# A change to a kernel

A Trainium2 kernel in raw Bass. Each change is traced through the code before it is run; then its result is given, and at the end why.

## The inputs

From the reference program:

~~~python
kernel_name = 'mk_prb_d1_jaxref_r8_286d53'
~~~

The reference program's inputs, by name, type and shape:

~~~text
L0_attn_hidden_states: float32 [2, 1024, 256]
L0_attn_Wq: float32 [256, 2048]
L0_attn_Wk: float32 [256, 512]
L0_attn_Wv: float32 [256, 512]
L0_attn_Wo: float32 [2048, 256]
L0_ffn_Wg: float32 [256, 8]
L0_ffn_w1: float32 [8, 256, 1024]
L0_ffn_w2: float32 [8, 1024, 256]
~~~

## The kernel

This version passes the check below. Parts that the changes do not touch are left out, as marked.

~~~python
import numpy as np
import concourse.bass as bass
from concourse import mybir
from contextlib import ExitStack
F32 = mybir.dt.float32
BF16 = mybir.dt.bfloat16
I32 = mybir.dt.int32
ALU = mybir.AluOpType
ACT = mybir.ActivationFunctionType
AX = mybir.AxisListType
P = 128
B, N, HID = 2, 1024, 256
H, KV, D = 16, 4, 128
GROUPS = H // KV
HD = GROUPS * D
KC = HID // P
CH = N // P
TILES = B * CH
TOK = B * N
QKV = HD + 2 * D
FF, E, TOP_K = 1024, 8, 2
FC = FF // P
CAP = -(-5 * TOK * TOP_K // (4 * E))
ST = CAP // P
SLOTS = E * CAP
HALF = CAP // 2
EPS = 1e-5
GATE_NORM = 16.0
SCALE = float(D) ** -0.5
BIG = 1e30
MID = D // 2 - 1
START = 1
EXP_AND_LN = 6
FAR = 8192.0
C_ID, C_CUM, C_STRICT, C_ONES, C_MIN = (P * i for i in range(5))
C_COS = 5 * P
C_SIN = C_COS + CH * (D // 2)
C_NSIN = C_SIN + CH * (D // 2)
C_RANK = C_NSIN + CH * (D // 2)
C_BASE = C_RANK + E
C_ALL = C_BASE + E
# ... lines 42 to 61 left out
    def __init__(self, eng, sem, base):
        self.eng, self.sem, self.base, self.n = eng, sem, base, 0
    def __call__(self, ins):
        self.n += 1
        ins.then_inc(self.sem, 1)
        self.eng.wait_ge(self.sem, self.base + self.n)
def build(nc, x, wq, wkv, wo, wg, w1, w2, const, constb, out):
    ctx = ExitStack()
    with ctx:
        def sb(name, shape, dt=F32):
            return ctx.enter_context(nc.sbuf_tensor(name, shape, dt))
        def sem(name):
            return ctx.enter_context(nc.semaphore(name))
        xdisp = nc.dram_tensor("xdisp", [SLOTS, HID], F32).ap()
        ydisp = nc.dram_tensor("ydisp", [SLOTS, HID], F32).ap()
        acc = sb("acc", [P, TILES, HID])
# ... lines 78 to 85 left out
        gate = sb("gate", [P, TOP_K, TILES])
        slot_in = sb("slot_in", [P, TOP_K, TILES], I32)
        slot_out = sb("slot_out", [P, TOP_K, TILES], I32)
        ARENA = 21900
        arena = sb("arena", [P, ARENA])
        at = [0]
        def take(n):
            at[0] += n
            assert at[0] <= ARENA, at[0]
            return arena[:, at[0] - n:at[0]]
        psS = ctx.enter_context(nc.psum_tensor("psS", [P, 2, 1024], F32))
        psR = ctx.enter_context(nc.psum_tensor("psR", [P, 3, 512], F32))
        psO = ctx.enter_context(nc.psum_tensor("psO", [P, 512], F32))
# ... lines 99 to 134 left out
        with nc.Block() as block:
            @block.sync
            def _(sp):
                sp.dma_start(acc[:, :, :], x.rearrange("(t p) d -> p t d", p=P)).then_inc(s_x, 16)
                sp.dma_start(cst[:, :], const).then_inc(s_cst, 16)
                sp.dma_start(cstb[:, :], constb).then_inc(s_cst, 16)
                sp.dma_start(wg_sb[:, :, :], wg).then_inc(s_wg, 16)
                sp.wait_ge(s_zero, 1)
                for e in range(SLOTS * HID // (P * 1024)):
                    rows = P * 1024 // HID
                    sp.dma_start(xdisp[e * rows:(e + 1) * rows, :].rearrange("(p r) d -> p (r d)", p=P),
                                 zero).then_inc(s_zfill, 16)
                sp.dma_start(wq_sb[:, :, :, :], wq).then_inc(s_wqkv, 16)
                sp.dma_start(wkv_sb[:, :, :, :], wkv).then_inc(s_wqkv, 16)
                sp.dma_start(wo_sb[:, :, :, :], wo).then_inc(s_wo, 16)
            @block.gpsimd
            def _(pool):
                pool.memset(zero, 0.0).then_inc(s_zero, 1)
                pool.wait_ge(s_slots, 1)
                pool.wait_ge(s_xn, 1)
                pool.wait_ge(s_zfill, 16 * (SLOTS * HID // (P * 1024)))
                for k in range(TOP_K):
                    for t in range(TILES):
                        pool.indirect_dma_start(
                            out=xdisp, out_offset=bass.IndirectOffsetOnAxis(ap=slot_in[:, k, t:t + 1], axis=0),
                            in_=xn[:, t, :], in_offset=None, bounds_check=SLOTS - 1,
                            oob_is_err=False).then_inc(s_scat, 16)
                pool.wait_ge(s_scat, 16 * TOP_K * TILES)
            @block.scalar
            def _(act):
                act.wait_ge(s_cen, 1)
                act.activation(xn[:, :, :], work, ACT.Square).then_inc(s_sq, 1)
                act.wait_ge(s_var, 1)
                act.activation(stat[:, 3, :], stat[:, 2, :], ACT.Sqrt).then_inc(s_std, 1)
                for i in range(TILES // 2):
                    act.wait_ge(s_tr, i + 1)
                    act.activation(xnT[:, :, 2 * i * P:2 * (i + 1) * P],
                                   psR[:, i % 2, :].rearrange("p (k t) -> p k t", k=KC), ACT.Copy).then_inc(s_xnT, 1)
                act.wait_ge(s_dl, 1)
                act.activation(small[1], small[0], ACT.Exp).then_inc(s_pe, 1)
            @block.tensor
            def _(pe):
                pe.wait_ge(s_cst, 32)
                pe.wait_ge(s_xn, 1)
                for i in range(TILES // 2):
                    if i >= 2:
                        pe.wait_ge(s_xnT, i - 1)
                    for k in range(KC):
                        for t in range(2):
                            last = pe.transpose(psR[:, i % 2, (k * 2 + t) * P:(k * 2 + t + 1) * P],
                                                xn[:, 2 * i + t, k * P:(k + 1) * P], ident)
                    last.then_inc(s_tr, 1)
                pe.wait_ge(s_xnT, TILES // 2)
                pe.wait_ge(s_wg, 16)
                for t in range(TILES):
                    for k in range(KC):
                        last = pe.matmul(psM[:, t * E:(t + 1) * E], xnT[:, k, t * P:(t + 1) * P], wg_sb[:, k, :],
                                         start=k == 0, stop=k == KC - 1)
                last.then_inc(s_lg, 1)
                pe.wait_ge(s_mask, 1)
                picked = small[5].rearrange("p t e -> p (t e)")
                pe.matmul(psM[:, 256:256 + TILES * E], cst[:, C_STRICT:C_STRICT + P], picked, start=True, stop=True)
                pe.matmul(psM[:, 384:384 + TILES * E], cst[:, C_ONES:C_ONES + P], picked, start=True, stop=True)\
                  .then_inc(s_pos, 1)
            @block.vector
            def _(dve):
                ch = Chain(dve, s_a, 0)
                def wide(v, n=HID):
                    return v.unsqueeze(2).broadcast_to([P, TILES, n])
                dve.wait_ge(s_x, 16)
                ch(dve.tensor_reduce(stat[:, 0, :], acc[:, :, :], AX.X, ALU.add))
                ch(dve.tensor_scalar(stat[:, 1, :], stat[:, 0, :], 1.0 / HID, None, ALU.mult))
                dve.tensor_tensor(work, acc[:, :, :], wide(stat[:, 1, :]), ALU.subtract).then_inc(s_cen, 1)
                dve.wait_ge(s_sq, 1)
                ch(dve.tensor_reduce(stat[:, 4, :], xn[:, :, :], AX.X, ALU.add))
                dve.tensor_scalar(stat[:, 2, :], stat[:, 4, :], 1.0 / HID, EPS, ALU.mult, ALU.add).then_inc(s_var, 1)
                dve.wait_ge(s_std, 1)
                ch(dve.reciprocal(stat[:, 5, :], stat[:, 3, :]))
                dve.tensor_tensor(xn[:, :, :], work, wide(stat[:, 5, :]), ALU.mult).then_inc(s_xn, 1)
                lg, lg2, eq, oh1, oh2, dl, pexp, slot, kept, tmp = (small[i] for i in (2, 3, 4, 6, 7, 0, 1, 8, 9, 10))
                m1, t1, m2, t2, den, r, e2 = (rt[:, i, :] for i in range(7))
# ... lines 216 to 228 left out
                ch(dve.tensor_tensor(oh2, tmp, wide(t2, E), ALU.is_equal))
                dve.tensor_tensor(small[5], oh1, oh2, ALU.add).then_inc(s_mask, 1)
                dve.wait_ge(s_pe, 1)
                ch(dve.tensor_reduce(den, pexp, AX.X, ALU.add))
# ... lines 233 to 279 left out
        XT = 3
        YT = 3
        XD_DEPS = 1
        xd_v = xdisp.rearrange("(e t p) d -> e p t d", e=E, p=P)
        yd_v = ydisp.rearrange("(e t p) d -> e p t d", e=E, p=P)
        with nc.Block() as block:
            @block.sync
            def _(sp):
                for s in range(2):
                    sp.dma_start(xd[:, s, :, :], xd_v[s]).then_inc(s_xd[s], 16)
                    sp.dma_start(w1_sb[:, s, :, :], w1[s]).then_inc(s_w1[s], 16)
                    sp.dma_start(w2_sb[:, s, :, :], w2[s]).then_inc(s_w2[s], 16)
                with sp.Fori(1, E // 2) as i:
                    for s in range(2):
                        e = 2 * i + s
                        sp.wait_ge(s_y, (e - 1) * YT)
                        sp.dma_start(xd[:, s, :, :], xd_v[bass.ds(e, 1)]).then_inc(s_xd[s], 16)
                        sp.dma_start(w1_sb[:, s, :, :], w1[bass.ds(e, 1)]).then_inc(s_w1[s], 16)
                        sp.dma_start(w2_sb[:, s, :, :], w2[bass.ds(e, 1)]).then_inc(s_w2[s], 16)
            @block.tensor
            def _(pe):
                with pe.Fori(0, E // 2) as i:
                    for s in range(2):
                        e = 2 * i + s
                        pe.wait_ge(s_xd[s], 16 * i + 16)
                        for j in range(XT):
                            pe.wait_ge(s_xdT, START + e * XT + max(j - 1, 0))
                            for t in range(2 * j, min(2 * j + 2, ST)):
                                for k in range(KC):
                                    last = pe.transpose(psR[:, j % 2, ((t % 2) * KC + k) * P:((t % 2) * KC + k + 1) * P],
                                                        xd[:, s, t, k * P:(k + 1) * P], ident)
                            last.then_inc(s_xt, 1)
                        pe.wait_ge(s_xdT, START + (e + 1) * XT)
                        pe.wait_ge(s_w1[s], 16 * i + 16)
                        for f in range(FC):
                            pe.wait_ge(s_hT, START + e * FC + max(f - 1, 0))
                            for n in range(2):
                                for k in range(KC):
                                    last = pe.matmul(psS[:, f % 2, n * 512:n * 512 + HALF],
                                                     w1_sb[:, s, k, f * P:(f + 1) * P],
                                                     xdT[:, k, n * HALF:(n + 1) * HALF],
                                                     start=k == 0, stop=k == KC - 1)
                            last.then_inc(s_h, 1)
                        pe.wait_ge(s_hT, START + (e + 1) * FC)
                        pe.wait_ge(s_w2[s], 16 * i + 16)
                        for j in range(YT):
                            pe.wait_ge(s_yd, START + e * YT + max(j - 1, 0))
                            bank = (psM, psO)[j % 2]
                            for t in range(2 * j, min(2 * j + 2, ST)):
                                for f in range(FC):
                                    last = pe.matmul(bank[:, (t % 2) * HID:(t % 2 + 1) * HID],
                                                     hT[:, f, t * P:(t + 1) * P], w2_sb[:, s, f, :],
                                                     start=f == 0, stop=f == FC - 1)
                            last.then_inc(s_y, 1)
            @block.vector
            def _(dve):
                dve.sem_inc(s_xdT, START)
                dve.sem_inc(s_hT, START)
                with dve.Fori(0, E // 2) as i:
                    for s in range(2):
                        e = 2 * i + s
                        for j in range(XT):
                            nt = min(2, ST - 2 * j)
                            dve.wait_ge(s_xt, e * XT + j + 1)
                            dve.tensor_copy(
                                xdT[:, :, 2 * j * P:(2 * j + nt) * P].rearrange("p k (t n) -> p t k n", n=P),
                                psR[:, j % 2, 0:nt * KC * P].rearrange("p (t k n) -> p t k n", k=KC, n=P))\
                               .then_inc(s_xdT, 1)
                        for f in range(FC):
                            dve.wait_ge(s_h, e * FC + f + 1)
                            dve.tensor_scalar(hT[:, f, :].rearrange("p (n c) -> p n c", n=2),
                                              psS[:, f % 2, :].rearrange("p (n c) -> p n c", n=2)[:, :, 0:HALF],
                                              0.0, None, ALU.max).then_inc(s_hT, 1)
            @block.scalar
            def _(act):
                act.sem_inc(s_yd, START)
                act.sem_inc(s_ys, START)
                with act.Fori(0, E // 2) as i:
                    for s in range(2):
                        e = 2 * i + s
                        act.wait_ge(s_ys, START + 16 * e)
                        for j in range(YT):
                            nt = min(2, ST - 2 * j)
                            act.wait_ge(s_y, e * YT + j + 1)
                            act.activation(yd[:, 2 * j:2 * j + nt, :],
                                           (psM, psO[:, :])[j % 2][:, 0:nt * HID].rearrange("p (t d) -> p t d", t=nt),
                                           ACT.Copy).then_inc(s_yd, 1)
                        act.wait_ge(s_yd, START + (e + 1) * YT)
                        act.dma_start(yd_v[bass.ds(e, 1)], yd).then_inc(s_ys, 16)
                act.wait_ge(s_ys, START + 16 * E)
        at[0] = 0
# ... lines 371 to 391 left out
        v_first = take(2 * D).rearrange("p (c d) -> p c d", d=D)
        qdT = take(2 * HD).rearrange("p (s n) -> p s n", s=2)
        kdT = take(P)
        kd = take(P)
        am = take(2 * HD).rearrange("p (s n) -> p s n", s=2)
        state = take(2 * D).rearrange("p (s n) -> p s n", s=2)
        state_sum = take(D)
        state_raw = take(D)
        prob = take(2 * N).rearrange("p (s n) -> p s n", s=2)
        hmx = take(GROUPS * 2)
        hden = take(GROUPS * 2)
        hrec = take(GROUPS * 2)
        pT = take(2 * CH * 2 * P).rearrange("p (s c h q) -> p s c h q", s=2, c=CH, h=2)
        oT = take(HD)
        GT = TILES // (B * KV)
        rows = take(TOP_K * GT * HID).rearrange("p (k t d) -> p k t d", k=TOP_K, t=GT)
        row_slot = sb("row_slot", [P, TOP_K, GT], I32)
        row_gate = take(TOP_K * GT).rearrange("p (k t) -> p k t", k=TOP_K)
        cos = cst[:, C_COS:C_SIN].rearrange("p (c d) -> p c d", c=CH)
        sin = cst[:, C_SIN:C_NSIN].rearrange("p (c d) -> p c d", c=CH)
        nsin = cst[:, C_NSIN:C_RANK].rearrange("p (c d) -> p c d", c=CH)
        xst_ready = sem("xst_ready")
        max_ready = sem("max_ready")
        k_copied = sem("k_copied")
        q_copied = sem("q_copied")
        v_ready = sem("v_ready")
        kln_ready = sem("kln_ready")
        den_ready = sem("den_ready")
        klog_ready = sem("klog_ready")
        rden_ready = sem("rden_ready")
        soft_ready = sem("soft_ready")
# ... lines 423 to 442 left out
        oT_ready = sem("oT_ready")
        acc_done = sem("acc_done")
        slot_ready = sem("slot_ready")
        rows_asked = sem("rows_asked")
        gathered = sem("gathered")
        row_gate_ready = sem("row_gate_ready")
        rows_added = sem("rows_added")
        act_own = sem("act_own")
        pool_own = sem("pool_own")
        dve_own = sem("dve_own")
        def turn_list(p):
            return [(what, p) for what in ("cum", "qrot", "krot", "qsoft", "ksoft")]
        def linear_list(p):
            return [("att", p)] + [("kd", p), ("outer", p)] * (p % CH < CH - 1)
        BANKS = 3
        before = [("q", 0), ("kv", 0)] + turn_list(0) + linear_list(0) + [("q", 1), ("kv", 1)]
        turns = []
        def probs_list(c, h):
            return [("pa", (c - 4) * GROUPS + h)] * (c >= 4) + [("pd", c * GROUPS + h)]
# ... lines 462 to 471 left out
        READ_BY = {"q": (q_copied, CH), "kv": (v_ready, CH), "cum": (dec_ready, CH), "qrot": (qT_ready, CH),
# ... lines 473 to 475 left out
        def nth(p):
            return p - p // CH
        def place(key):
            return R0 + turns.index(key) if key in turns else before.index(key)
        def bank(*key):
            return psR[:, (place(key) - R0) % BANKS, :]
        def filled(eng, g, *key):
            eng.wait_ge(rfill, START + g * RT + place(key) + 1)
        def keys_of(c):
            return kT_first if c % CH == 0 else kT
        def values_of(p):
            return v_first[:, p % CH, :] if p % CH < 2 else v_sb[:, p % CH, :]
        with nc.Block() as block:
            @block.tensor
            def _(pe):
                def begin(g, *key):
# ... lines 492 to 499 left out
                    for (what, i), groups_ago in last:
                        read, times = READ_BY[what]
                        count = (nth(i) if what in ("kd", "outer") else i) + 1 - groups_ago * times
                        pe.wait_ge(read, START + g * times + max(count, 0))
                    return bank(*key)
                def project(g, p):
                    head = (g + p // CH) & (KV - 1)
                    pe.wait_ge(xst_ready, START + g * CH + p + 1)
                    r = begin(g, "q", p)
                    for k in range(KC):
                        last = pe.matmul(r, xst[:, p % 2, k, :], wq_sb[:, bass.ds(head, 1), k, :],
                                         start=k == 0, stop=k == KC - 1)
                    last.then_inc(rfill, 1)
                    r = begin(g, "kv", p)
                    for k in range(KC):
                        last = pe.matmul(r[:, 0:2 * D], xst[:, p % 2, k, :], wkv_sb[:, bass.ds(head, 1), k, :],
                                         start=k == 0, stop=k == KC - 1)
                    last.then_inc(rfill, 1)
                def sum_decays(g, p):
                    u = g * CH + p
                    pe.wait_ge(klog_ready, START + u + 1)
                    r = begin(g, "cum", p)
                    pe.matmul(r[:, 0:P], klog, cum, start=True, stop=True).then_inc(rfill, 1)
                def turn_rotated(g, p):
                    u = g * CH + p
                    pe.wait_ge(rot_ready, START + u + 1)
                    r = begin(g, "qrot", p)
                    for h in range(GROUPS):
                        last = pe.transpose(r[:, h * P:(h + 1) * P], qk_rot[:, h, :], ident)
                    last.then_inc(rfill, 1)
                    r = begin(g, "krot", p)
                    pe.transpose(r[:, 0:P], qk_rot[:, GROUPS, :], ident).then_inc(rfill, 1)
                def turn_soft(g, p):
                    u = g * CH + p
                    pe.wait_ge(soft_ready, START + u + 1)
                    r = begin(g, "qsoft", p)
                    for h in range(GROUPS):
                        last = pe.transpose(r[:, h * P:(h + 1) * P], qk_soft[:, h, :], ident)
                    last.then_inc(rfill, 1)
                    r = begin(g, "ksoft", p)
                    pe.transpose(r[:, 0:P], qk_soft[:, GROUPS, :], ident).then_inc(rfill, 1)
                def linear(g, p):
                    u = g * CH + p
                    pe.wait_ge(kdT_ready, START + u + 1)
                    pe.wait_ge(qdT_ready, START + u + 1)
                    pe.wait_ge(v_ready, START + u + 1)
                    r = begin(g, "att", p)
                    pe.matmul(r, kdT, qdT[:, p % 2, :], start=True, stop=True).then_inc(rfill, 1)
                    if p % CH < CH - 1:
                        r = begin(g, "kd", p)
                        pe.transpose(r[:, 0:P], kdT, ident).then_inc(rfill, 1)
                def outer(g, p):
                    if p % CH < CH - 1:
                        u = g * CH + p
                        pe.wait_ge(kd_ready, START + g * (CH - 1) + nth(p) + 1)
                        r = begin(g, "outer", p)
                        pe.matmul(r[:, 0:D], kd, values_of(p), start=True, stop=True).then_inc(rfill, 1)
                def score(g, c, h):
                    n = c * GROUPS + h
                    if h == 0:
                        pe.wait_ge(qT_ready, START + g * CH + c + 1)
                        pe.wait_ge(kT_ready, START + g * CH + c + 1)
                        if c == 1:
                            pe.wait_ge(first_moved, START + 2 * g + 2)
                    if n >= 2:
                        pe.wait_ge(exped, START + g * CH * GROUPS + n - 1)
                    keys = (c % CH + 1) * P
                    q, k = qT[:, c % 2, h * P:(h + 1) * P], keys_of(c)
                    for k0 in range(0, keys - P, 512):
                        k1 = min(k0 + 512, keys - P)
                        pe.matmul(psS[:, h % 2, k0:k1], q, k[:, k0:k1], start=True, stop=True)
                    own = psS[:, h % 2, keys - P:keys]
                    pe.matmul(own, q, k[:, keys - P:keys], start=True, stop=False)
                    pe.matmul(own, identb, causalb, start=False, stop=True).then_inc(scored, 1)
                def turn_probs(g, c, h):
                    n = c * GROUPS + h
                    pe.wait_ge(scaled, START + g * CH * GROUPS + n + 1)
                    k0 = 0
                    if c >= 4:
                        r = begin(g, "pa", n - 4 * GROUPS)
                        for kb in range(4):
                            last = pe.transpose(r[:, kb * P:(kb + 1) * P], prob[:, h % 2, kb * P:(kb + 1) * P], ident)
                        last.then_inc(rfill, 1)
                        k0 = 4
                    r = begin(g, "pd", n)
                    for kb in range(k0, c + 1):
                        last = pe.transpose(r[:, (kb - k0) * P:(kb - k0 + 1) * P],
                                            prob[:, h % 2, kb * P:(kb + 1) * P], ident)
                    last.then_inc(rfill, 1)
                def weigh(g, c, j):
                    u = g * CH + c
                    cols = slice(j * 2 * P, (j + 1) * 2 * P)
                    if j == 0:
                        pe.wait_ge(oT_ready, START + u)
                    if c:
                        pe.wait_ge(state_ready, START + g * (CH - 1) + c)
                        pe.matmul(psO[:, cols], state[:, c % 2, :], qdT[:, c % 2, cols], start=True, stop=False)
                    if c >= 4:
                        pe.wait_ge(pT_act, START + g * 4 * GROUPS + (c - 4) * GROUPS + 2 * j + 2)
                    pe.wait_ge(pT_dve, START + u * GROUPS + 2 * j + 2)
                    for kb in range(c + 1):
                        last = pe.matmul(psO[:, cols], values_of(0) if c == 0 else v_sb[:, kb, :],
                                         pT[:, j, kb, :, :].rearrange("p h q -> p (h q)"),
                                         start=c == 0, stop=kb == c)
                    last.then_inc(pv_done, 1)
                def outputs(g, c):
                    pe.wait_ge(oT_ready, START + g * CH + c + 1)
                    r = begin(g, "out", c)
                    for h in range(GROUPS):
                        last = pe.matmul(r[:, 0:HID], oT[:, h * P:(h + 1) * P],
                                         wo_sb[:, bass.ds(g & (KV - 1), 1), h, :],
                                         start=h == 0, stop=h == GROUPS - 1)
                    last.then_inc(rfill, 1)
# ... lines 613 to 622 left out
                project(0, 1)
                score(0, 0, 0)
                score(0, 0, 1)
                with pe.Fori(0, B * KV) as g:
                    for c in range(CH):
                        sum_decays(g, c + 1)
                        if c:
                            score(g, c, 1)
                            weigh(g, c - 1, 1)
                        turn_probs(g, c, 0)
                        turn_rotated(g, c + 1)
                        score(g, c, 2)
                        turn_soft(g, c + 1)
                        if c:
                            outputs(g, c - 1)
                        turn_probs(g, c, 1)
                        linear(g, c + 1)
                        score(g, c, 3)
                        weigh(g, c, 0)
                        project(g, c + 2)
                        turn_probs(g, c, 2)
                        outer(g, c + 1)
                        score(g, c + 1, 0)
                        turn_probs(g, c, 3)
                    score(g, CH, 1)
                    weigh(g, CH - 1, 1)
                    outputs(g, CH - 1)
            @block.scalar
            def _(act):
                def read_qkv(g, p):
                    filled(act, g, "q", p)
                    act.wait_ge(rot_ready, START + g * CH + p)
                    act.wait_ge(klog_ready, START + g * CH + p)
# ... lines 656 to 663 left out
                    act.activation(values_of(p), bank("kv", p)[:, D:2 * D], ACT.Copy).then_inc(v_ready, 1)
                def soften(g, p, heads):
                    u = g * CH + p
                    act.wait_ge(soft_ready, START + u)
                    act.wait_ge(max_ready, START + u + 1)
                    for h in heads:
                        last = act.activation(qk_exp[:, h, :], qk_sb[:, h, :], ACT.Exp,
                                              bias=nmx[:, h:h + 1], accum_out=den[:, h:h + 1])
                    last.then_inc(den_ready, 1)
                def log_sigmoid(own, g, p):
                    act.wait_ge(k_copied, START + g * CH + p + 1)
                    own(act.activation(kabs, qk_sb[:, GROUPS, :], ACT.Abs))
                    own(act.activation(kex, kabs, ACT.Exp, scale=-1.0))
                    act.activation(kln, kex, ACT.Ln, bias=1.0).then_inc(kln_ready, 1)
                def decays(own, g, p):
                    u = g * CH + p
                    filled(act, g, "cum", p)
                    G, e = bank("cum", p), edge[:, p % 2, :]
                    act.wait_ge(raw_ready, START + g * (CH - 1) + max(nth(p) - 1, 0))
                    if p > 1:
                        act.wait_ge(state_ready, START + g * (CH - 1) + p - 2)
                    act.activation(e[:, 0:1], G[:, MID:MID + 1], ACT.Copy)
                    own(act.activation(e[:, 1:2], G[:, MID:MID + 1], ACT.Copy, scale=-1.0))
                    act.activation(e[:, 2:3], G[:, MID:MID + 1], ACT.Exp)
                    act.activation(e[:, 3:4], G[:, P - 1:P], ACT.Exp, bias=e[:, 1:2])
                    act.wait_ge(qdT_ready, START + u)
                    act.wait_ge(kdT_ready, START + u)
                    act.activation(dec_n, G[:, 0:P], ACT.Exp, scale=-1.0, bias=e[:, 0:1])
                    act.activation(dec_p, G[:, 0:P], ACT.Exp, bias=e[:, 1:2]).then_inc(dec_ready, 1)
                def rotated(g, p):
                    filled(act, g, "qrot", p)
                    act.wait_ge(scored, START + GROUPS * (g * CH + max(p - 1, 0)))
                    act.activation(qT[:, p % 2, :], bank("qrot", p), ACT.Copy, scale=SCALE).then_inc(qT_ready, 1)
                    filled(act, g, "krot", p)
                    if p == CH:
                        act.wait_ge(first_moved, START + 2 * g + 2)
                    dst = kT_first if p % CH == 0 else kT[:, p * P:(p + 1) * P]
                    act.activation(dst, bank("krot", p)[:, 0:P], ACT.Copy).then_inc(kT_ready, 1)
                def exps(g, c, h):
                    n = c * GROUPS + h
                    keys = (c % CH + 1) * P
                    act.wait_ge(hmax_ready, START + g * CH * GROUPS + n + 1)
                    if n >= 2:
                        filled(act, g, "pd", n - 2)
                    i = (c % 2) * GROUPS + h
                    act.activation(prob[:, h % 2, 0:keys], psS[:, h % 2, 0:keys], ACT.Exp, bias=hmx[:, i:i + 1],
                                   accum_out=hden[:, i:i + 1]).then_inc(exped, 1)
                def columns(g, c, h):
                    if c >= 4:
                        n = (c - 4) * GROUPS + h
                        filled(act, g, "pa", n)
                        act.wait_ge(pv_done, START + 2 * (g * CH + c - 1) + h // 2 + 1)
                        act.activation(pT[:, h // 2, 0:4, h % 2, :], bank("pa", n).rearrange("p (k q) -> p k q", k=4),
                                       ACT.Copy).then_inc(pT_act, 1)
                def turned_keys(g, p):
                    if p % CH < CH - 1:
                        filled(act, g, "kd", p)
                        act.activation(kd, bank("kd", p)[:, 0:P], ACT.Copy).then_inc(kd_ready, 1)
                def read_out(g, c):
                    act.wait_ge(pv_done, START + 2 * (g * CH + c + 1))
                    act.activation(oT, psO[:, :], ACT.Copy).then_inc(oT_ready, 1)
# ... lines 725 to 731 left out
                for p in range(2):
                    read_qkv(0, p)
                    log_sigmoid(own, 0, p)
                    soften(0, p, range(0, 3))
                    soften(0, p, range(3, GROUPS + 1))
                    if p == 0:
                        decays(own, 0, p)
                        rotated(0, p)
                        turned_keys(0, p)
                exps(0, 0, 0)
                exps(0, 0, 1)
                first = own.n
                with act.Fori(0, B * KV) as g:
                    own = Chain(act, act_own, START + first + g * 3 * CH)
                    for c in range(CH):
                        decays(own, g, c + 1)
                        if c:
                            exps(g, c, 1)
                            read_out(g, c - 1)
                        columns(g, c, 0)
                        rotated(g, c + 1)
                        exps(g, c, 2)
                        columns(g, c, 1)
                        turned_keys(g, c + 1)
                        exps(g, c, 3)
                        read_qkv(g, c + 2)
                        log_sigmoid(own, g, c + 2)
                        columns(g, c, 2)
                        soften(g, c + 2, range(0, 3))
                        exps(g, c + 1, 0)
                        columns(g, c, 3)
                        soften(g, c + 2, range(3, GROUPS + 1))
                    exps(g, CH, 1)
                    read_out(g, CH - 1)
                    assert own.n == 3 * CH
            @block.vector
            def _(dve):
                causal_min = cst[:, C_MIN:C_MIN + P].unsqueeze(1).broadcast_to([P, GROUPS, P])
                def channel_max(g, p):
                    dve.wait_ge(k_copied, START + g * CH + p + 1)
                    dve.wait_ge(den_ready, START + 2 * (g * CH + p))
                    dve.tensor_reduce(nmx[:, 0:GROUPS + 1], qk_sb, AX.X, ALU.max, negate=True).then_inc(max_ready, 1)
                def log_decay(g, p):
                    dve.wait_ge(kln_ready, START + g * CH + p + 1)
                    if p:
                        filled(dve, g, "cum", p - 1)
                    dve.scalar_tensor_tensor(out=klog, in0=qk_sb[:, GROUPS, :], scalar=0.0, in1=kln, op0=ALU.min,
                                             op1=ALU.subtract).then_inc(klog_ready, 1)
                def soft_sums(g, p):
                    dve.wait_ge(den_ready, START + 2 * (g * CH + p + 1))
                    dve.wait_ge(soft_ready, START + g * CH + p)
                    dve.reciprocal(rden[:, 0:GROUPS + 1], den[:, 0:GROUPS + 1]).then_inc(rden_ready, 1)
                def start_state(g, p):
                    if p % CH:
                        dve.wait_ge(dec_ready, START + g * CH + p + 1)
                        dve.wait_ge(raw_ready, START + g * (CH - 1) + p)
                        dve.wait_ge(pv_done, START + 2 * (g * CH + p - 1))
                        dve.tensor_scalar(state[:, p % 2, :], state_raw, edge[:, p % 2, 2:3], None, ALU.mult)\
                           .then_inc(state_ready, 1)
                def decayed(g, p):
                    u = g * CH + p
                    dve.wait_ge(dec_ready, START + u + 1)
                    filled(dve, g, "qsoft", p)
                    dve.wait_ge(pv_done, START + 2 * (g * CH + max(p - 1, 0)))
                    dve.tensor_tensor(qdT[:, p % 2, :].rearrange("p (h t) -> p h t", t=P),
                                      bank("qsoft", p).rearrange("p (h t) -> p h t", t=P),
                                      dec_p.unsqueeze(1).broadcast_to([P, GROUPS, P]), ALU.mult).then_inc(qdT_ready, 1)
                    filled(dve, g, "ksoft", p)
                    dve.tensor_tensor(kdT, bank("ksoft", p)[:, 0:P], dec_n, ALU.mult).then_inc(kdT_ready, 1)
                def masked(g, p):
                    filled(dve, g, "att", p)
                    dve.tensor_tensor(am[:, p % 2, :].rearrange("p (h t) -> p h t", t=P),
                                      bank("att", p).rearrange("p (h t) -> p h t", t=P), causal_min,
                                      ALU.min).then_inc(am_ready, 1)
                def add_state(own, g, p):
                    if p % CH < CH - 1:
                        filled(dve, g, "outer", p)
                        m = bank("outer", p)[:, 0:D]
                        if p % CH:
                            own(dve.tensor_tensor(state_sum, m, state[:, p % 2, :], ALU.add))
                            m = state_sum
                        dve.tensor_scalar(state_raw, m, edge[:, p % 2, 3:4], None, ALU.mult).then_inc(raw_ready, 1)
                def head_max(g, c, h):
                    dve.wait_ge(scored, START + (g * CH + c) * GROUPS + h + 1)
                    i = (c % 2) * GROUPS + h
                    dve.tensor_reduce(hmx[:, i:i + 1], psS[:, h % 2, 0:(c % CH + 1) * P], AX.X, ALU.max, negate=True)\
                       .then_inc(hmax_ready, 1)
                def head_sum(g, c, h):
                    n = START + (g * CH + c) * GROUPS + h + 1
                    dve.wait_ge(exped, n)
                    i = (c % 2) * GROUPS + h
                    dve.reciprocal(hrec[:, i:i + 1], hden[:, i:i + 1]).then_inc(hrec_ready, 1)
                    dve.wait_ge(hrec_ready, n)
                    pr = prob[:, h % 2, 0:(c + 1) * P]
                    dve.tensor_scalar(pr, pr, hrec[:, i:i + 1], None, ALU.mult).then_inc(scaled, 1)
                def columns(g, c, h):
                    n = c * GROUPS + h
                    filled(dve, g, "pd", n)
                    dve.wait_ge(pv_done, START + (2 * (g * CH + c - 1) + h // 2 + 1 if c else 2 * CH * g))
                    r, k0 = bank("pd", n), 4 if c >= 4 else 0
                    if c > k0:
                        dve.tensor_copy(pT[:, h // 2, k0:c, h % 2, :], r[:, 0:(c - k0) * P].rearrange("p (k q) -> p k q", q=P))
                    dve.wait_ge(am_ready, START + g * CH + c + 1)
                    dve.tensor_tensor(pT[:, h // 2, c, h % 2, :], r[:, (c - k0) * P:(c - k0 + 1) * P],
                                      am[:, c % 2, h * P:(h + 1) * P], ALU.add).then_inc(pT_dve, 1)
                def add_out(g, c):
                    filled(dve, g, "out", c)
                    dve.wait_ge(rows_added, START + TOP_K * GT * g)
                    dve.wait_ge(acc_done, START + g * CH)
                    rows_c = acc[:, bass.ds(((g >> 2) & (B - 1)) * CH + c, 1), :].rearrange("p t d -> p (t d)")
                    dve.scalar_tensor_tensor(out=rows_c, in0=bank("out", c)[:, 0:HID], scalar=0.5, in1=rows_c,
                                             op0=ALU.mult, op1=ALU.add).then_inc(acc_done, 1)
                def add_rows(g):
                    dve.tensor_copy(row_gate, gate[:, :, bass.ds(g * GT, GT)]).then_inc(row_gate_ready, 1)
                    dve.wait_ge(row_gate_ready, START + g + 1)
                    dve.wait_ge(gathered, 16 * TOP_K * GT * (g + 1))
                    dve.wait_ge(acc_done, START + g * CH + CH)
                    for k in range(TOP_K):
                        for t in range(GT):
                            if k:
                                dve.wait_ge(rows_added, START + TOP_K * GT * g + GT * (k - 1) + t + 1)
                            rows_t = acc[:, bass.ds(g * GT + t, 1), :].rearrange("p t d -> p (t d)")
                            dve.scalar_tensor_tensor(out=rows_t, in0=rows[:, k, t, :], scalar=row_gate[:, k, t:t + 1],
                                                     in1=rows_t, op0=ALU.mult, op1=ALU.add).then_inc(rows_added, 1)
                def move_first(g):
                    dve.wait_ge(pv_done, START + g * 2 * CH)
                    dve.wait_ge(v_ready, START + g * CH + 2)
                    dve.tensor_copy(v_sb[:, 0:2, :], v_first).then_inc(first_moved, 1)
                    dve.wait_ge(kT_ready, START + g * CH + 1)
                    dve.tensor_copy(kT[:, 0:P], kT_first).then_inc(first_moved, 1)
                for counted in (max_ready, first_moved, klog_ready, rden_ready, qdT_ready, kdT_ready, am_ready,
                                raw_ready, state_ready, hmax_ready, hrec_ready, scaled, pT_dve, acc_done,
                                row_gate_ready, rows_added, dve_own):
                    dve.sem_inc(counted, START)
                own = Chain(dve, dve_own, START)
                for p in range(2):
                    channel_max(0, p)
                    log_decay(0, p)
                    soft_sums(0, p)
                    if p == 0:
                        decayed(0, p)
                        masked(0, p)
                        add_state(own, 0, p)
                head_max(0, 0, 0)
                head_max(0, 0, 1)
                assert own.n == 0
                with dve.Fori(0, B * KV) as g:
                    own = Chain(dve, dve_own, START + g * (CH - 2))
                    for c in range(CH):
                        head_sum(g, c, 0)
                        if c:
                            head_max(g, c, 1)
                        columns(g, c, 0)
                        if c == 0:
                            move_first(g)
                        head_sum(g, c, 1)
                        head_max(g, c, 2)
                        start_state(g, c + 1)
                        decayed(g, c + 1)
                        if c:
                            add_out(g, c - 1)
                        columns(g, c, 1)
                        masked(g, c + 1)
                        head_sum(g, c, 2)
                        head_max(g, c, 3)
                        channel_max(g, c + 2)
                        columns(g, c, 2)
                        log_decay(g, c + 2)
                        head_sum(g, c, 3)
                        add_state(own, g, c + 1)
                        head_max(g, c + 1, 0)
                        columns(g, c, 3)
                        soft_sums(g, c + 2)
                    head_max(g, CH, 1)
                    add_out(g, CH - 1)
                    add_rows(g)
                    assert own.n == CH - 2
            @block.gpsimd
            def _(pool):
                half = D // 2
                def stage(g, p):
                    b = ((g + p // CH) >> 2) & (B - 1)
                    if p >= 2:
                        filled(pool, g, "kv", p - 2) if p - 2 >= 2 else pool.wait_ge(v_ready, START + g * CH + p - 1)
                    pool.tensor_copy(xst[:, p % 2, :, :], xnT[:, :, bass.ds(b * N + (p % CH) * P, P)])\
                        .then_inc(xst_ready, 1)
                def rotate(own, g, p):
                    u = g * CH + p
                    def table(t, n):
                        return t[:, p % CH, :].unsqueeze(1).broadcast_to([P, n, half])
                    pool.wait_ge(k_copied, START + u + 1)
                    pool.wait_ge(q_copied, START + u + 1)
                    pool.tensor_tensor(rope_a.rearrange("p h (i d) -> p (h i) d", i=2),
                                       qk_sb.rearrange("p h (i d) -> p (h i) d", i=2),
                                       table(cos, 2 * (GROUPS + 1)), ALU.mult)
                    pool.tensor_tensor(rope_b[:, :, 0:half], qk_sb[:, :, half:D], table(nsin, GROUPS + 1), ALU.mult)
                    own(pool.tensor_tensor(rope_b[:, :, half:D], qk_sb[:, :, 0:half], table(sin, GROUPS + 1), ALU.mult))
                    if p:
                        filled(pool, g, "krot", p - 1)
                    pool.tensor_tensor(qk_rot, rope_a, rope_b, ALU.add).then_inc(rot_ready, 1)
                def soften(g, p):
                    u = g * CH + p
                    pool.wait_ge(rden_ready, START + u + 1)
                    if p:
                        filled(pool, g, "ksoft", p - 1)
                    pool.tensor_tensor(qk_soft, qk_exp,
                                       rden[:, 0:GROUPS + 1].unsqueeze(2).broadcast_to([P, GROUPS + 1, D]),
                                       ALU.mult).then_inc(soft_ready, 1)
                def fetch_rows(g):
                    pool.wait_ge(rows_added, START + TOP_K * GT * g)
                    pool.tensor_copy(row_slot[:, :, :], slot_out[:, :, bass.ds(g * GT, GT)]).then_inc(slot_ready, 1)
                    pool.wait_ge(slot_ready, START + g + 1)
                    pool.sem_inc(rows_asked, 1)
                    for k in range(TOP_K):
                        for t in range(GT):
                            pool.indirect_dma_start(
                                out=rows[:, k, t, :], out_offset=None, in_=ydisp,
                                in_offset=bass.IndirectOffsetOnAxis(ap=row_slot[:, k, t:t + 1], axis=0))\
                                .then_inc(gathered, 16)
                for counted in (xst_ready, soft_ready, rot_ready, slot_ready, pool_own):
                    pool.sem_inc(counted, START)
                own = Chain(pool, pool_own, START)
                stage(0, 0)
                stage(0, 1)
                for p in range(2):
                    rotate(own, 0, p)
                    soften(0, p)
                first = own.n
                with pool.Fori(0, B * KV) as g:
                    own = Chain(pool, pool_own, START + first + g * CH)
                    for c in range(CH):
                        stage(g, c + 2)
                        rotate(own, g, c + 2)
                        soften(g, c + 2)
                        if c == 1:
                            fetch_rows(g)
                    assert own.n == CH
        s_out = sem("s_out")
        with nc.Block() as block:
            @block.sync
            def _(sp):
                sp.dma_start(out.rearrange("(t p) d -> p t d", p=P), acc[:, :, :]).then_inc(s_out, 16)
                sp.wait_ge(s_out, 16)
def kernel(L0_attn_hidden_states, L0_attn_Wq, L0_attn_Wk, L0_attn_Wv, L0_attn_Wo, L0_ffn_Wg, L0_ffn_w1, L0_ffn_w2):
    import concourse.bacc as bacc
    from concourse.bass_utils import run_bass_kernel_spmd
    def rows_on_partitions(w):
        w = np.asarray(w)
        w = w.reshape(w.shape[:-2] + (w.shape[-2] // P, P, w.shape[-1]))
        return np.ascontiguousarray(np.moveaxis(w, -2, -3))
    def by_head(w, n):
        return rows_on_partitions(w).reshape(P, KC, KV, n).transpose(0, 2, 1, 3)
# ... lines 984 to 996 left out
    ins = [nc.dram_tensor(f"in_{n}", a.shape, mybir.dt.from_np(a.dtype), kind="ExternalInput").ap()
           for n, a in arrays.items()]
    out = nc.dram_tensor("out", (TOK, HID), F32, kind="ExternalOutput").ap()
# ... lines 1000 to 1003 left out
~~~

## The check

Each version is built for the chip and then run in the instruction-level simulator with its race detector on. The run must end, and the outputs must be finite and agree with the reference within bounds. A version can fail by a data race, a semaphore race, a deadlock, NaN or inf, wrong values, a read of memory that it has not written, or a refusal by the build. The simulator fills memory that was never written with NaN and refuses most reads of bytes that still belong to an earlier tile.

## Change 1, to the kernel above

~~~diff
--- before.py
+++ after.py
@@ -404,6 +404,7 @@
         pT = take(2 * CH * 2 * P).rearrange("p (s c h q) -> p s c h q", s=2, c=CH, h=2)
         oT = take(HD)
         GT = TILES // (B * KV)
+        ADD_ROWS = 3
         rows = take(TOP_K * GT * HID).rearrange("p (k t d) -> p k t d", k=TOP_K, t=GT)
         row_slot = sb("row_slot", [P, TOP_K, GT], I32)
         row_gate = take(TOP_K * GT).rearrange("p (k t) -> p k t", k=TOP_K)
@@ -636,8 +637,8 @@
                         if c:
                             outputs(g, c - 1)
                         turn_probs(g, c, 1)
+                        score(g, c, 3)
                         linear(g, c + 1)
-                        score(g, c, 3)
                         weigh(g, c, 0)
                         project(g, c + 2)
                         turn_probs(g, c, 2)
@@ -744,11 +745,12 @@
                 with act.Fori(0, B * KV) as g:
                     own = Chain(act, act_own, START + first + g * 3 * CH)
                     for c in range(CH):
-                        decays(own, g, c + 1)
                         if c:
                             exps(g, c, 1)
+                        decays(own, g, c + 1)
+                        columns(g, c, 0)
+                        if c:
                             read_out(g, c - 1)
-                        columns(g, c, 0)
                         rotated(g, c + 1)
                         exps(g, c, 2)
                         columns(g, c, 1)
@@ -836,23 +838,24 @@
                                       am[:, c % 2, h * P:(h + 1) * P], ALU.add).then_inc(pT_dve, 1)
                 def add_out(g, c):
                     filled(dve, g, "out", c)
-                    dve.wait_ge(rows_added, START + TOP_K * GT * g)
-                    dve.wait_ge(acc_done, START + g * CH)
+                    dve.wait_ge(rows_added, START + TOP_K * GT * g + min(max(c + 1 - ADD_ROWS, 0), TOP_K * GT))
+                    dve.wait_ge(acc_done, START + g * CH + c)
                     rows_c = acc[:, bass.ds(((g >> 2) & (B - 1)) * CH + c, 1), :].rearrange("p t d -> p (t d)")
                     dve.scalar_tensor_tensor(out=rows_c, in0=bank("out", c)[:, 0:HID], scalar=0.5, in1=rows_c,
                                              op0=ALU.mult, op1=ALU.add).then_inc(acc_done, 1)
-                def add_rows(g):
-                    dve.tensor_copy(row_gate, gate[:, :, bass.ds(g * GT, GT)]).then_inc(row_gate_ready, 1)
-                    dve.wait_ge(row_gate_ready, START + g + 1)
-                    dve.wait_ge(gathered, 16 * TOP_K * GT * (g + 1))
-                    dve.wait_ge(acc_done, START + g * CH + CH)
-                    for k in range(TOP_K):
-                        for t in range(GT):
-                            if k:
-                                dve.wait_ge(rows_added, START + TOP_K * GT * g + GT * (k - 1) + t + 1)
-                            rows_t = acc[:, bass.ds(g * GT + t, 1), :].rearrange("p t d -> p (t d)")
-                            dve.scalar_tensor_tensor(out=rows_t, in0=rows[:, k, t, :], scalar=row_gate[:, k, t:t + 1],
-                                                     in1=rows_t, op0=ALU.mult, op1=ALU.add).then_inc(rows_added, 1)
+                def add_rows(g, c):
+                    if c == ADD_ROWS - 1:
+                        dve.tensor_copy(row_gate, gate[:, :, bass.ds(g * GT, GT)]).then_inc(row_gate_ready, 1)
+                    if 0 <= c - ADD_ROWS < TOP_K * GT:
+                        k, t = divmod(c - ADD_ROWS, GT)
+                        if c == ADD_ROWS:
+                            dve.wait_ge(row_gate_ready, START + g + 1)
+                            dve.wait_ge(gathered, 16 * TOP_K * GT * (g + 1))
+                        dve.wait_ge(acc_done, START + g * CH + c)
+                        dve.wait_ge(rows_added, START + TOP_K * GT * g + c - ADD_ROWS)
+                        rows_t = acc[:, bass.ds(g * GT + t, 1), :].rearrange("p t d -> p (t d)")
+                        dve.scalar_tensor_tensor(out=rows_t, in0=rows[:, k, t, :], scalar=row_gate[:, k, t:t + 1],
+                                                 in1=rows_t, op0=ALU.mult, op1=ALU.add).then_inc(rows_added, 1)
                 def move_first(g):
                     dve.wait_ge(pv_done, START + g * 2 * CH)
                     dve.wait_ge(v_ready, START + g * CH + 2)
@@ -867,8 +870,8 @@
                 for p in range(2):
                     channel_max(0, p)
                     log_decay(0, p)
-                    soft_sums(0, p)
                     if p == 0:
+                        soft_sums(0, p)
                         decayed(0, p)
                         masked(0, p)
                         add_state(own, 0, p)
@@ -881,6 +884,7 @@
                         head_sum(g, c, 0)
                         if c:
                             head_max(g, c, 1)
+                        soft_sums(g, c + 1)
                         columns(g, c, 0)
                         if c == 0:
                             move_first(g)
@@ -894,17 +898,16 @@
                         masked(g, c + 1)
                         head_sum(g, c, 2)
                         head_max(g, c, 3)
+                        columns(g, c, 2)
+                        head_sum(g, c, 3)
                         channel_max(g, c + 2)
-                        columns(g, c, 2)
                         log_decay(g, c + 2)
-                        head_sum(g, c, 3)
+                        head_max(g, c + 1, 0)
                         add_state(own, g, c + 1)
-                        head_max(g, c + 1, 0)
                         columns(g, c, 3)
-                        soft_sums(g, c + 2)
+                        add_rows(g, c)
                     head_max(g, CH, 1)
                     add_out(g, CH - 1)
-                    add_rows(g)
                     assert own.n == CH - 2
             @block.gpsimd
             def _(pool):
@@ -955,14 +958,15 @@
                 stage(0, 1)
                 for p in range(2):
                     rotate(own, 0, p)
-                    soften(0, p)
+                    if p == 0:
+                        soften(0, p)
                 first = own.n
                 with pool.Fori(0, B * KV) as g:
                     own = Chain(pool, pool_own, START + first + g * CH)
                     for c in range(CH):
+                        soften(g, c + 1)
                         stage(g, c + 2)
                         rotate(own, g, c + 2)
-                        soften(g, c + 2)
                         if c == 1:
                             fetch_rows(g)
                     assert own.n == CH
~~~

### Trace

1. The diff, in order.
 - `ADD_ROWS = 3` is a Python constant.
 - PE: `score(g, c, 3)` (psS half 1) moves before `linear` (psR).
 - ACT: `exps(g, c, 1)` moves before `decays`; `columns(g, c, 0)` moves before `read_out`.
 - DVE `add_out`: new counts on `rows_added` and `acc_done`.
 - DVE `add_rows(g, c)`: one row update per trip; touches `row_gate`, `rows`, `acc`.
 - DVE: `soft_sums` is one trip later (`den`, `rden`); `channel_max`, `head_max(c+1, 0)` and others are reordered.
 - Pool: `soften` is one trip later (`qk_soft`), before `stage`.

2. `add_out`/`add_rows` counts. GT = 16/8 = 2, so TOP_K·GT = 4.
 - `add_rows` updates at c = 3, 4, 5, 6, with (k,t) = (0,0), (0,1), (1,0), (1,1).
 - `add_out(g, c-1)` precedes it in trip c. At c = 3, `acc_done >= START+8g+3` is met by add_out 0, 1, 2; `rows_added >= START+4g` is already met. At c = 6 the counts are 6 and 4g+3, both met.
 - `add_out(g, 2)`, in trip 3, asks max(0,0) = 0. `add_out(g, 3)`, in trip 4, asks 1, made in trip 3. `add_out(g, 7)`, after the loop, asks min(5,4) = 4, made in trip 6.
 - At the next g, `add_out(0)` asks 4(g+1) and 8(g+1), both met.
 
 No DVE wait asks for its own future increment.

3. Can two updates of one `acc` row overlap? Tile g·2+t can equal tile b·8+c. Each `add_rows` waits for all earlier `add_out`s and `add_rows`, and each `add_out` for all earlier updates of both kinds. Every in-place access is ordered by a completion count, one of the cures that the Trainium skill names for a same-engine read-after-write on VectorE. Both are additions, so the new order keeps the sum.

4. `rows`, `row_gate` and `row_slot`.
 - `fetch_rows` runs at Pool c = 1 after `rows_added >= START+4g`, so the previous rows are consumed. `gathered >= 64(g+1)` asks for all four DMAs, each adding 16. The Trainium skill says a partial count proves nothing about which bytes landed; here the whole total is asked for, and the next group cannot start early.
 - `row_gate` is written at c = 2; its old readers ended under `add_out(7)`'s full `rows_added` wait. Its first new read, at c = 3, follows `row_gate_ready >= START+g+1`.
 - Can the gather starve, with DVE waiting at c = 3? Pool trip 1 needs rden for p = 2 (DVE trip 1), `k_copied`/`q_copied` for p = 3 (ACT trip 1) and krot 2 (PE trip 1). All precede DVE trip 3.

5. `soft_sums` moved.
 - The prologue does p = 0; trips c = 0..7 do p = 1..8; the next g starts at its p = 1 after its p = 0 was done as 8. No gap.
 - In trip c it waits `den_ready` for p = c+1, posted by ACT `soften(c+1)` at the end of trip c-1 (p = 1 in the prologue), and `soft_ready` through c.
 - Is `den` overwritten first? ACT `soften(g, c+2)` waits `soft_ready >= START+c+2` (plus 8g): Pool has finished p = c+1, which needs rden(c+1). That also protects `qk_exp`. `rden` is rewritten only after Pool finished p-1.
 - `channel_max(c+2)` waits for both `den_ready` increments of c+1 before replacing `nmx`.

6. Pool order: the old sequence was rotate(c+1), soften(c+1), stage(c+2), rotate(c+2). The new loop gives the same; only `fetch_rows` now falls before soften(3). Chain counts: `first` = 2, then eight rotates per g, so `START + first + g * CH` still fits.

7. Is there a cycle at a middle trip? Take c = 5. psR has three banks, so a fill waits for the reader three places back, going by `bank` and `READ_BY`; `begin` is partly left out, as is the tail of the `turns` list. Printed PE order is cum, pa0, pd0, qrot, krot, qsoft, ksoft, out, pa1, pd1, att, kd, q, kv, pa2, pd2, outer, pa3, pd3.
 - `exps(5,1)` needs `hmax` from DVE after score(5,1), which needs exps(4,3). DVE has no wait on this trip's `decays` before that `head_max`.
 - `decays(6)` follows; it frees cum for qrot. `columns(5,0)` needs pa0, which needs `scaled` (5,0) and pa3's earlier reader; it then frees pa0's bank for krot.
 - `read_out(4)` needs weigh(4,1), which PE issues before pa0. No wait from pa0 back to `read_out` exists, so the swap closes.
 - DVE `soft_sums(6)` lets Pool soften 6, PE fill qsoft, DVE run `decayed(6)`. `columns(5,0)` on DVE frees pd0 before qsoft needs it.
 - DVE `columns(5,2)` needs pd2: PE passes project(7) after `columns(5,1)` freed pd1 and `masked` freed att; pd2 waits for q's reader in ACT `read_qkv(7)`, which follows `exps(5,3)`. That needs score(5,3), now earlier.
 - ACT `soften(7)` needs `channel_max(7)`. DVE reaches it after `columns(5,2)` and `head_sum(5,3)`, whose `exped` ACT has already posted.
 - `head_max(6,0)` needs score(6,0), after outer(6); outer's fill needs `kd` and kv's reader, not `add_state`. `add_state` then reads it before `columns(5,3)`.
 
 No cycle appears.

8. First trip, c < 4. pd2 waits for kd's reader, outer for q's, pd3 for kv's; all ACT, before the `soften` that waits for DVE. At g = 0, c = 0, `soft_sums(0,1)` needs prologue `soften(0,1)`, which waits for Pool's p = 0 and DVE's `channel_max(0,1)`, both in the prologues. `move_first` keeps its place, and score at c = 1 keeps its wait. Closed.

9. Score moved: score(c,3) waits for `exped` through (c,1), so psS half 1 has been read by `exps`, which itself waited for `head_max`. It uses psS, not psR, so the fill sequence is unchanged. `qT[:, c%2]` is not replaced until the scores of c are counted.

10. Overwrites under the ACT move.
 - `exps(c,1)` writes `prob` half 1 after `filled(act, g, "pd", n - 2)`.
 - `columns(c,0)` writes pT half 0 after `pv_done` of weigh(c-1,0).
 - `read_out` still precedes weigh(c,0), which waits for `oT_ready`.
 - The `own` chain still takes three calls per trip; DVE's takes six, p = 1..6.

11. Last trip: c = 7 issues `soft_sums(8)`, `soften(8)` and turn_soft(8), equal in number. `add_rows(7)` emits nothing; `add_out(7)` finds its counts met. The four row updates per g are all made, so the output is complete.

12. Every traced count is met by earlier work and every overwritten buffer has a completion wait. The riskiest new access is `add_rows` on `acc` between two `add_out`s; `dve.wait_ge(acc_done, START + g * CH + c)` with `add_out`'s new `rows_added` count closes it. What remains open is the left-out part of `begin`, `read_qkv` and `turns`, whose order the change does not alter. The forecast is a pass.

Verdict before the run: it passes the check (chance of passing: 88 in 100).

### Result

The version passed the check.

## Why change 1 passed

A near version deadlocked:

~~~text
DeadlockException: Deadlock detected!
simulate(): machine quiescent with 5 timeline(s) still parked — deadlock:
  The program has branches, so an instruction said to be still to come may never run.
  Core 0: PL is stuck at I-4613 (RegisterAlu, just before kernel.py:940): rden_ready (Sem143) is 66 and must be >= 67. Everything found on this core that adds to it has run; DVE I-4199 (Reciprocal, kernel.py:785) is the last in program order.
[cut]
~~~

From that version to this one:

~~~diff
--- before.py
+++ after.py
@@ -959,12 +959,13 @@
                 for p in range(2):
                     rotate(own, 0, p)
-                    soften(0, p)
+                    if p == 0:
+                        soften(0, p)
                 first = own.n
                 with pool.Fori(0, B * KV) as g:
                     own = Chain(pool, pool_own, START + first + g * CH)
                     for c in range(CH):
+                        soften(g, c + 1)
                         stage(g, c + 2)
                         rotate(own, g, c + 2)
-                        soften(g, c + 2)
                         if c == 1:
                             fetch_rows(g)
~~~

The easiest place to break was the handshake on `rden_ready`. In this version DVE makes one `soft_sums` in its prologue (p = 0) and one per trip, `soft_sums(g, c + 1)`: 1 + 64 = 65 increments. With START = 1 the semaphore ends at 66. Pool waits for `START + u + 1` with u = g * CH + p.

The passing Pool code keeps step: `if p == 0:` before the prologue's `soften(0, p)`, then `soften(g, c + 1)` in the loop. Its last call has g = 7, p = 8, u = 64, so it waits for 66, which is met.

The near version differs in that Pool hunk alone. It softened p = 0 and 1 in the prologue and `soften(g, c + 2)` in the loop. Its last call has u = 56 + 9 = 65 and waits for 67. The message shows exactly this: `rden_ready` "is 66 and must be >= 67", with every increment found on the core already run. So it is a missing final increment, not a cycle. The stuck Pool wait is likely that last `soften`; the other parked timelines are not named.

The deciding rule comes from the code's counts, confirmed by the message: a wait needs as many increments as it asks for.

The moved `acc` updates are closed by the `acc_done` and `rows_added` counts in `add_out` and `add_rows`.

The trace in hindsight. The forecast was right. Steps 5 and 11 decided it: p = 1 to 8 on DVE, and last calls `soft_sums(8)`, `soften(8)`, `turn_soft(8)`.

Step 6 is false in "only `fetch_rows` now falls before soften(3)". The last old call, `soften(7, 9)`, also drops out, so Pool makes 65 soften calls instead of 66. That removed call is the near version's whole fault.

The trace never formed the totals 66 and 67. Step 7's bank order and step 11's "equal in number" for PE rest partly on left-out lines. The pass settles both in the simulator; a run on a chip is not run.

To carry over, when a producer's calls in a software-pipelined loop move one trip later, add up prologue plus loop increments and compare the total with the consumer's largest wait in its final trip; where that wait is larger, as in the near version, shift the consumer's prologue and index by the same amount.
